# A change to a kernel

A Trainium2 kernel in raw Bass. Each change is traced through the code before it is run; then its result is given, and at the end why.

## The inputs

From the reference program:

~~~python
kernel_name = 'mk_recurrent_d2_jaxref_r8_0e0e1d'
~~~

The reference program's inputs, by name, type and shape:

~~~text
L0_attn_x: float32 [4, 1024, 128]
L0_attn_Wk: float32 [128, 128]
L0_attn_Wq: float32 [128, 128]
L0_attn_Wv: float32 [128, 128]
L0_attn_Wa: float32 [128, 128]
L0_attn_Wb: float32 [128, 128]
L0_ffn_w1_w: float32 [512, 128]
L0_ffn_w1_s: float32 [512]
L0_ffn_w2_w: float32 [512, 128]
L0_ffn_w2_s: float32 [512]
L0_ffn_h1_w: float32 [512, 512]
L0_ffn_h1_s: float32 [512]
L0_ffn_h2_w: float32 [512, 512]
L0_ffn_h2_s: float32 [512]
L0_ffn_w3_w: float32 [128, 512]
L0_ffn_w3_s: float32 [128]
L1_attn_Wq: float32 [128, 512]
L1_attn_bq: float32 [512]
L1_attn_Wk: float32 [128, 512]
L1_attn_bk: float32 [512]
L1_attn_Wv: float32 [128, 512]
L1_attn_bv: float32 [512]
L1_attn_Wo: float32 [512, 128]
L1_attn_bo: float32 [128]
L1_attn_alpha: float32 [8, 64]
L1_attn_aug_param: float32 [1, 8, 64]
L1_attn_ln_scale: float32 [128]
L1_attn_ln_bias: float32 [128]
L1_ffn_W_qkv: float32 [128, 384]
L1_ffn_b_qkv: float32 [384]
L1_ffn_W_gate: float32 [128, 8]
L1_ffn_b_gate: float32 [8]
L1_ffn_W_experts: float32 [8, 128, 128]
L1_ffn_b_experts: float32 [8, 128]
~~~

## The kernel

This version passes the check below. Parts that the changes do not touch are left out, as marked.

~~~python
from contextlib import ExitStack
import concourse.bass as bass
from concourse import mybir
ALU = mybir.AluOpType
ACT = mybir.ActivationFunctionType
F32 = mybir.dt.float32
F32R = mybir.dt.float32r
I32 = mybir.dt.int32
AX = mybir.AxisListType
P = 128
B, S, D = 4, 1024, 128
NT = S // P
CH = 512
NCH = S // CH
TPC = CH // P
HID = 512
KM = HID // P
H1, HD1 = 8, 64
HM, HDM = 16, 8
GH = 4
NG = HM // GH
E = 8
QUAD = 32
LN_EPS, LN1_EPS = 1e-5, 1e-6
SAFE = 40.0
UNITS = NG * NT * GH
G_EXP_AT = 20
NORM = NT + 6
SETUP = NORM + GH + 17
L1_BANKS = ((2, 4), (2, 6))
H_BANKS = ((0, 1, 2, 3), (4, 5, 6, 7))
W3_BANKS, GT_BANKS = (0, 4), (1, 7)
MQ_BANKS = (4, 5, 0, 1)
STK_BANKS = (4, 6)
L1_BESIDE = (1, 3, 4, 5)
ON_BANKS = (6, 7, 2, 3)
EX_BANKS = (0, 2, 6)
_W1, _H1, _H2, _W3 = (0, 1), (2, 3, 4, 5), (6, 7, 8, 9), (10,)
W_BLOCKS = _W1 + _W1 + _H1 + _H1 + _H2 + _H2[:3] + _W3 + _H2[3:] + _W3
COL = {}
_at = 0
for _name, _n in (("w1s", KM), ("w2s", KM), ("h1s", KM), ("h2s", KM), ("w3s", 1), ("bq", KM), ("bk", KM),
                  ("bv", KM), ("aug", KM), ("alpha", KM), ("mbq", 1), ("mbk", 1), ("row24", 1)):
    COL[_name] = _at
    _at += _n
NCOL = _at
CI, CO, CHD, CBM, CSEL, CMASK = 0, 128, 256, 288, 304, 816
NCST = 816 + NT * E
FW1, FW2, FH1, FH2, FW3 = 0, HID, 2 * HID, 2 * HID + KM * HID, 2 * HID + 2 * KM * HID
NFW = FW3 + KM * D
LQ, LK, LV, LM, LE, LG = 0, HID, 2 * HID, 3 * HID, 3 * HID + 3 * D, 3 * HID + 3 * D + E * D
NLW = LG + E
class Signal:
    def __init__(self, ctx, nc, name, per, start=0):
        self.sem, self.per, self.name, self.given = ctx.enter_context(nc.semaphore(name)), per, name, 0
        self.start = start
    def at(self, b, k):
        return b * self.per + k + self.start
    def check(self):
        assert self.given == self.per, (self.name, self.given, self.per)
def build_program(nc, x, fw, lw, aw, wo, cst, cols, rows, bexp, out):
    with ExitStack() as ctx:
        def sb(name, shape, dt=F32):
            return ctx.enter_context(nc.sbuf_tensor(name, shape, dt))
        def sem(name):
            return ctx.enter_context(nc.semaphore(name))
        def sig(name, per=1, start=0):
            return Signal(ctx, nc, name, per, start)
# ... lines 69 to 87 left out
        spl = sb("spl", [P, 4, S], F32R)
        big = sb("big", [P, 2, 4, S])
        kz = sb("kz", [P, GH, S], F32R)
        hid = sb("hid", [P, 2, 2, KM, CH], F32R)
        wk = sb("wk", [P, 4 * S])
        vaug = sb("vaug", [P, NT * HM * (HDM + 1) + QUAD])
        st = sb("st", [P, NT * 18])
        sm = sb("sm", [P, 12, NT * E])
        mx = sb("mx", [P, NT])
        negT = sb("negT", [NT, P], F32R)
        ct = sb("ct", [NT * E, P])
        bias_m = sb("bias_m", [P, HM])
# ... lines 100 to 102 left out
        bn = st[:, 0:NT * 6].rearrange("p (t k) -> p t k", k=6)
        lnw = st[:, NT * 6:NT * 10].rearrange("p (k t) -> p k t", k=4)
        mean, var, rstd, half, mean1, var1, rstd1, shift1 = (st[:, NT * i:NT * (i + 1)] for i in range(10, 18))
        xn0 = big[:, 1, 2, :].rearrange("p (t d) -> p t d", d=D)
        xnv = xn[:, :].rearrange("p (t d) -> p t d", d=D)
        att, g2, fin, moe = (big[:, 0, i, :].rearrange("p (t d) -> p t d", d=D) for i in range(4))
        def hidden(buf, part, kk):
            if buf < 2:
                return hid[:, buf, part, kk, :]
            return spl[:, 2 * part + kk // 2, (kk % 2) * CH:(kk % 2 + 1) * CH]
        s_nat = wk[:, 0:S]
        act32 = [wk[:, S + i * CH:S + (i + 1) * CH] for i in range(3)]
        uaug = wk[:, S + 3 * CH:S + 3 * CH + NT * (D + 1)].rearrange("p (t n) -> p t n", n=D + 1)
        negrow = spl[0:1, 2, :]
        vaug4 = vaug[:, 0:NT * HM * (HDM + 1)].rearrange("p (t h n) -> p t h n", t=NT, n=HDM + 1)
        q1, v1 = big[:, 0], big[:, 1]
        q_st, k_st = hid[:, 0].rearrange("p a k n -> p (a k n)").rearrange("p (g n) -> p g n", g=NG), \
            hid[:, 1].rearrange("p a k n -> p (a k n)").rearrange("p (g n) -> p g n", g=NG)
        prob = big
        gT = big[:, 0, 0, :]
        ps = ctx.enter_context(nc.psum_tensor("ps", [P, 8, CH], F32))
        wblk_in = [sig("wblk_in%d" % i, 8 * len(W_BLOCKS)) for i in range(2)]
        wblk_used = sig("wblk_used", len(W_BLOCKS), 1)
        loaded, bexp_in = sem("loaded"), sem("bexp_in")
        setup_v, setup_a, setup_p = sem("setup_v"), sem("setup_a"), sem("setup_p")
        half_set = sem("half_set")
        x_in = sig("x_in", 16)
        chain = sig("chain", 181, 1)
        xT_mm, x_hi, x_lo = sig("xT_mm", 4, 2), sig("x_hi", 4, 2), sig("x_lo", 4, 2)
        r_mm, r_hi, r_lo = sig("r_mm", 2), sig("r_hi", 2), sig("r_lo", 2)
        u_mm, u_ok = sig("u_mm", 2), sig("u_ok", 2)
        max_mm, row_max = sig("max_mm", NT), sig("row_max", NT)
        maxT, neg_ok, negrow_in = sig("maxT"), sig("neg_ok"), sig("negrow_in", 16)
        l1_mm, l1_act, hid_hi, hid_lo = sig("l1_mm", 16), sig("l1_act", 8), sig("hid_hi", 24), sig("hid_lo", 24)
        sc_mm, sc_exp = sig("sc_mm", 16), sig("sc_exp", 16)
        pv_mm, pv_norm = sig("pv_mm", NT), sig("pv_norm", NT)
        h_mm, h_act = sig("h_mm", 16), sig("h_act", 16)
        w3_mm, w3_act, gnat_mm, res_ok = sig("w3_mm", 2), sig("w3_act", 2), sig("gnat_mm", 2), sig("res_ok", 2)
        ln_ok, var_ok, rstd_ok = sig("ln_ok", 2), sig("var_ok", 3), sig("rstd_ok", 3)
        var1_ok, rstd1_ok, stats1_ok, xn0_ok = sig("var1_ok"), sig("rstd1_ok"), sig("stats1_ok"), sig("xn0_ok")
        qs_ok, gate_in, o_ok, sum_ok = sig("qs_ok", 8), sig("gate_in"), sig("o_ok", 2), sig("sum_ok", 2)
        qk_mm, q_copy, prod_ok = sig("qk_mm", 16), sig("q_copy", 8), sig("prod_ok", 8)
        hs_mm, hs_sub, hs_exp, attn_ok = sig("hs_mm", 2), sig("hs_sub"), sig("hs_exp"), sig("attn_ok")
        v_mm, v_copy, bc_mm, u1_ok = sig("v_mm", 8), sig("v_copy", 8), sig("bc_mm", 8), sig("u1_ok", 8)
# ... lines 147 to 161 left out
        stored = sig("stored", 32, 1)
        def col(name, k=0):
            return cols_sb[:, COL[name] + k:COL[name] + k + 1]
        def up(signal, ins, n=1):
            signal.given += n
            return ins.then_inc(signal.sem, n)
# ... lines 168 to 180 left out
        def var_terms(tiles):
            tl = slice(tiles[0], tiles[-1] + 1)
            return lnw[:, 2, tl], lnw[:, 3, tl]
        block = ctx.enter_context(nc.Block())
        @block.sync
        def _(sp):
            def load_x(i):
                return sp.dma_start(xnext[:, :, :], x[bass.ds(i, 1)].rearrange("o (t p) d -> p (o t) d", p=P))
# ... lines 189 to 193 left out
            sp.dma_start(bigf[:, 0:NFW], fw).then_inc(loaded, 16)
            sp.dma_start(wk[:, 0:NLW], lw).then_inc(loaded, 16)
            sp.dma_start(wo_sb[:, :], wo).then_inc(loaded, 16)
            sp.dma_start(rows_sb[:, :], rows).then_inc(loaded, 16)
# ... lines 198 to 202 left out
            def weight_blocks(b, first, last):
                for n_ in range(first, last):
                    if n_ >= 2:
                        sp.wait_ge(wblk_used.sem, wblk_used.at(b, n_ - 1))
                    else:
                        sp.wait_ge(wblk_used.sem, wblk_used.at(b, 0))
                    at = W_BLOCKS[n_] * HID
                    sp.dma_start(wblk[:, n_ % 2, :], fw[:, at:at + HID]).then_inc(wblk_in[n_ % 2].sem, 16)
            with sp.Fori(0, B) as b:
                with sp.If(wide > 0):
                    weight_blocks(b, 0, 2)
                sp.wait_ge(neg_ok.sem, neg_ok.at(b, 1))
                up(negrow_in, sp.dma_start(negrow[:, :].bitcast(F32), negT[:, :].bitcast(F32)), 16)
                with sp.If(wide > 0):
# ... lines 217 to 228 left out
        def _(v):
            n = [0]
            def done(ins):
                ins.then_inc(setup_v, 1)
                n[0] += 1
            done(v.memset(bexp_sb[:, :], 0.0))
            v.wait_ge(x_in.sem, 16)
            layer_norm_stats(v, done, lambda: v.wait_ge(setup_v, n[0]), xnext, range(NT), mean1, LN_EPS)
            v.tensor_tensor(var1, *var_terms(range(NT)), ALU.add).then_inc(var1_ok.sem, 1)
            v.wait_ge(rstd1_ok.sem, 1)
            v.scalar_tensor_tensor(shift1, mean1, -1.0, rstd1, ALU.mult, ALU.mult).then_inc(stats1_ok.sem, 1)
            v.wait_ge(loaded, 16 * 7)
            bigf = big[:, :, :, :].rearrange("p a g n -> p (a g n)")
# ... lines 242 to 268 left out
            v.wait_ge(setup_p, 3)
            done(v.tensor_scalar(iflag[:, 0:1], ps[:, 2, 0:1], 0.0, None, ALU.is_gt))
            v.wait_ge(setup_v, NORM + GH + 17)
            for c in range(NCH):
                v.wait_ge(x_hi.sem, c + 1)
                v.tensor_tensor(xt_lo[:, c * CH:(c + 1) * CH], ps[:, 4 + c, :], xt_hi[:, c * CH:(c + 1) * CH].bitcast(F32),
                                ALU.subtract).then_inc(x_lo.sem, 1)
            with v.Fori(0, B) as b:
                k = [0]
                def step(ins):
                    k[0] += 1
                    up(chain, ins)
                def own(but=0):
                    v.wait_ge(chain.sem, chain.at(b, k[0] - but))
                def normalise(src, dst, tiles):
                    for t in tiles:
                        ins = v.tensor_scalar(dst[:, t, :], src[:, t, :], mean[:, t:t + 1], rstd[:, t:t + 1],
                                              ALU.subtract, ALU.mult)
                        if t < tiles[-1]:
                            step(ins)
                    return ins
                def split_rest(lo, hi, bank, c, sig_mm, n_mm, sig_hi, sig_lo):
                    v.wait_ge(sig_hi.sem, sig_hi.at(b, n_mm))
                    up(sig_lo, v.tensor_tensor(lo[:, c * CH:(c + 1) * CH], ps[:, bank, :],
                                               hi[:, c * CH:(c + 1) * CH].bitcast(F32), ALU.subtract))
                def split_hidden(n_, buf, m):
                    src = act32[n_ % 3]
                    up(hid_hi, v.tensor_copy(hidden(buf, 0, m), src))
                    v.wait_ge(hid_hi.sem, hid_hi.at(b, n_ + 1))
                    up(hid_lo, v.tensor_tensor(hidden(buf, 1, m), src, hidden(buf, 0, m).bitcast(F32), ALU.subtract))
                own()
                v.wait_ge(fin_ok.sem, fin_ok.at(b, 0))
                for c in range(NCH):
                    split_rest(spl[:, 1], spl[:, 0], 2 + c, c, r_mm, c + 1, r_hi, r_lo)
                def row_maximum(t):
                    v.wait_ge(max_mm.sem, max_mm.at(b, t + 1))
                    bank = 6 if t % 2 == 0 else 0
                    up(row_max, v.tensor_reduce(mx[:, t:t + 1], ps[:, bank:bank + 2, :], AX.XY, ALU.max))
                for t in range(NT):
                    row_maximum(t)
                step(v.memset(uaug[:, :, D:D + 1], 1.0))
                v.wait_ge(maxT.sem, maxT.at(b, 1))
                up(neg_ok, v.tensor_scalar(negT[:, :], ps[0:NT, 6, 0:P], -1.0, None, ALU.mult))
                def gate_unit(c, m):
                    n_ = c * KM + m
                    v.wait_ge(l1_mm.sem, l1_mm.at(b, 2 * n_ + 2))
                    v.wait_ge(l1_act.sem, l1_act.at(b, n_ + 1))
                    h_ = act32[n_ % 3]
                    step(v.scalar_tensor_tensor(h_, ps[:, L1_BANKS[c][m % 2] + 1, :], col("w2s", m), h_, ALU.mult, ALU.mult))
                    own()
                    split_hidden(n_, 2 * c, m)
                def act_units(first, first_hid, buf):
                    for m in range(KM):
                        v.wait_ge(h_act.sem, h_act.at(b, first + m + 1))
                        split_hidden(first_hid + m, buf, m)
                def residual(c):
                    v.wait_ge(gnat_mm.sem, gnat_mm.at(b, c + 1))
                    own()
                    sl = slice(c * CH, (c + 1) * CH)
                    step(v.tensor_tensor(s_nat[:, sl], s_nat[:, sl], ps[:, GT_BANKS[c], :], ALU.mult))
                    own()
                    flat = lambda a_: a_[:, :, :].rearrange("p t d -> p (t d)")[:, sl]
                    up(res_ok, v.tensor_tensor(flat(xres), flat(xnext), s_nat[:, sl], ALU.add))
                    v.wait_ge(res_ok.sem, res_ok.at(b, c + 1))
                for m in range(KM):
                    gate_unit(0, m)
                for t in range(NT):
                    v.wait_ge(pv_mm.sem, pv_mm.at(b, t + 1))
                    o = ps[:, 4 + t % 2, 0:D + 1]
                    step(v.reciprocal(mrow[:, 0:1], o[:, D:D + 1]))
                    own()
                    up(pv_norm, v.tensor_scalar(s_nat[:, t * D:(t + 1) * D], o[:, 0:D], mrow[:, 0:1], None, ALU.mult))
                    v.wait_ge(pv_norm.sem, pv_norm.at(b, t + 1))
                    if t in L1_BESIDE:
                        gate_unit(1, L1_BESIDE.index(t))
                act_units(0, 8, 1)
                act_units(4, 12, 0)
                act_units(8, 16, 2)
                def block_norm(c):
                    tiles = range(c * TPC, (c + 1) * TPC)
                    layer_norm_stats(v, step, own, xres, tiles, mean, LN_EPS)
                    up(var_ok, v.tensor_tensor(var[:, tiles[0]:tiles[-1] + 1], *var_terms(tiles), ALU.add))
                    v.wait_ge(rstd_ok.sem, rstd_ok.at(b, c + 1))
                    up(ln_ok, normalise(xres, xnv, tiles))
                residual(0)
                block_norm(0)
                act_units(12, 20, 1)
                split_rest(xt_lo, xt_hi, 6, 0, xT_mm, 1, x_hi, x_lo)
                residual(1)
                block_norm(1)
                def products(c):
                    for m in range(KM):
                        u = c * KM + m
                        v.wait_ge(qk_mm.sem, qk_mm.at(b, 2 * u + 2))
                        v.wait_ge(q_copy.sem, q_copy.at(b, u + 1))
                        up(prod_ok, v.scalar_tensor_tensor(wk[:, u * CH:(u + 1) * CH], ps[:, 2 * (u % 3) + 1, :], col("bk", m),
                                                           q1[:, m, c * CH:(c + 1) * CH], ALU.add, ALU.mult))
                products(0)
                split_rest(xt_lo, xt_hi, 7, 1, xT_mm, 2, x_hi, x_lo)
                products(1)
                w3d = lambda i: sm[:, i, :].rearrange("p (t e) -> p t e", e=E)
                over_e = lambda i: sm[:, i, 0:NT].unsqueeze(2).broadcast_to([P, NT, E])
                def softmax8_shift(src, shifted):
                    step(v.tensor_reduce(sm[:, 0, 0:NT], src, AX.X, ALU.max))
                    own()
                    up(shifted, v.tensor_tensor(w3d(1), src, over_e(0), ALU.subtract))
                def softmax8_divide(exp_done):
                    v.wait_ge(exp_done.sem, exp_done.at(b, 1))
                    step(v.tensor_reduce(sm[:, 3, 0:NT], w3d(2), AX.X, ALU.add))
                    own()
                    step(v.reciprocal(sm[:, 4, 0:NT], sm[:, 3, 0:NT]))
                    own()
                    return v.tensor_tensor(w3d(5), w3d(2), over_e(4), ALU.mult)
                v.wait_ge(hs_mm.sem, hs_mm.at(b, 2))
                step(v.tensor_copy(sm[:, 6, :].rearrange("p (c n) -> p c n", c=2), ps[:, 6:8, 0:TPC * H1]))
                own()
                softmax8_shift(w3d(6), hs_sub)
                for i in range(4):
                    j, c = i // 2, i % 2
                    v.wait_ge(mq_hi.sem, mq_hi.at(b, i + 1))
                    up(mq_lo, v.scalar_tensor_tensor(spl[:, 2 * j + 1, c * CH:(c + 1) * CH], ps[:, MQ_BANKS[i], :],
                                                     col(("mbq", "mbk")[j]), spl[:, 2 * j, c * CH:(c + 1) * CH].bitcast(F32),
                                                     ALU.add, ALU.subtract))
                    if c == 1:
                        step(v.tensor_reduce(qk_max[:, j:j + 1], spl[:, 2 * j, :].bitcast(F32), AX.X, ALU.max,
                                             apply_absolute_value=True))
                    if i == 1:
                        up(attn_ok, softmax8_divide(hs_exp))
                own()
                step(v.scalar_tensor_tensor(qk_max[:, 2:3], qk_max[:, 0:1], -1.002 / HDM ** 0.5, qk_max[:, 1:2],
                                            ALU.mult, ALU.mult))
                own()
                up(bnd_in, v.tensor_scalar(sm[:, 7, 0:HM], cst_sb[:, CBM:CBM + HM], qk_max[:, 2:3], None, ALU.mult))
                for c in range(NCH):
                    v.wait_ge(mv_mm.sem, mv_mm.at(b, c + 1))
# ... lines 404 to 418 left out
                def load_kz(g4, g):
                    rg = slice(QUAD * g, QUAD * (g + 1))
                    up(kz_ok, v.tensor_copy(kz[rg, g, :], k_st[rg, g4, :].bitcast(F32)))
# ... lines 422 to 439 left out
                with v.If(need_max > 0):
                    for gt in range(NG * NT):
                        g4, t = gt // NT, gt % NT
                        for g in range(GH):
# ... lines 444 to 447 left out
                            v.tensor_reduce(mbuf[:, QUAD * g + 3 * HDM:QUAD * g + 3 * HDM + 1],
                                            ps[:, (0 if n_ % 2 == 0 else 2):(2 if n_ % 2 == 0 else 4), :],
                                            AX.XY, ALU.max, negate=True).then_inc(gen_mx.sem, 1)
                        v.wait_ge(gen_T.sem, gen_T.at(b, gt + 1))
                        qs = q_st[:, g4, t * P:(t + 1) * P]
                        v.tensor_tensor(qs, qs.bitcast(F32), ps[:, 6 + gt % 2, 0:P], ALU.add).then_inc(gen_add.sem, 1)
                with v.Else():
                    v.sem_inc(gen_mx.sem, gen_mx.per)
# ... lines 456 to 518 left out
                def finish_sum(c):
                    tl = slice(c * TPC, (c + 1) * TPC)
                    v.wait_ge(ex_ok.sem, ex_ok.at(b, (c + 1) * TPC))
                    own()
                    up(sum_ok, v.tensor_tensor(att[:, tl, :], att[:, tl, :], moe[:, tl, :], ALU.add))
                def finish(c):
                    tl = slice(c * TPC, (c + 1) * TPC)
                    v.wait_ge(g2_ok.sem, g2_ok.at(b, c + 1))
                    step(v.tensor_tensor(g2[:, tl, :], g2[:, tl, :], xnv[:, tl, :], ALU.mult))
                    own()
                    up(fin_ok, v.tensor_tensor(fin[:, tl, :], g2[:, tl, :], xres[:, tl, :], ALU.add))
# ... lines 530 to 549 left out
        def _(g_):
            g_.memset(half, -0.5).then_inc(half_set, 1)
            g_.memset(big[:, 1, 3, :], 0.0).then_inc(half_set, 1)
            g_.wait_ge(half_set, 2)
            g_.wait_ge(var1_ok.sem, 1)
# ... lines 555 to 571 left out
        def _(a):
            def normalise_next(signal):
                for t in range(NT):
                    ins = a.activation(xn0[:, t, :], xnext[:, t, :], ACT.Identity, bias=shift1[:, t:t + 1],
                                       scale=rstd1[:, t:t + 1])
                ins.then_inc(signal, 1)
# ... lines 578 to 587 left out
            with a.Fori(0, B) as b:
                def split_head(hi, bank, c, sig_mm, n_mm, sig_hi):
                    a.wait_ge(sig_mm.sem, sig_mm.at(b, n_mm))
                    up(sig_hi, a.activation(hi[:, c * CH:(c + 1) * CH], ps[:, bank, :], ACT.Copy))
                for c in range(NCH):
                    split_head(spl[:, 0], 2 + c, c, r_mm, c + 1, r_hi)
                for c in range(NCH):
                    a.wait_ge(u_mm.sem, u_mm.at(b, c + 1))
                    up(u_ok, a.activation(uaug[:, c * TPC:(c + 1) * TPC, 0:D],
                                          ps[:, 4 + c, :].rearrange("p (t d) -> p t d", d=D), ACT.Copy))
                def silu_units(c):
                    for m in range(KM):
                        u = c * KM + m
                        a.wait_ge(l1_mm.sem, l1_mm.at(b, 2 * u + 1))
                        n_ = u
                        if n_ >= 3:
                            a.wait_ge(hid_lo.sem, hid_lo.at(b, n_ - 2))
                        up(l1_act, a.activation(act32[n_ % 3], ps[:, L1_BANKS[c][m % 2], :], ACT.Silu, scale=col("w1s", m)))
                def gelu_units(first, first_hid, name, banks):
                    for m in range(KM):
                        n_ = first_hid + m
                        a.wait_ge(h_mm.sem, h_mm.at(b, first + m + 1))
                        a.wait_ge(hid_lo.sem, hid_lo.at(b, n_ - 2))
                        up(h_act, a.activation(act32[n_ % 3], ps[:, banks[m], :], ACT.Gelu, scale=col(name, m)))
                def silu_g(c):
                    a.wait_ge(w3_mm.sem, w3_mm.at(b, c + 1))
                    up(w3_act, a.activation(gT[:, c * CH:(c + 1) * CH], ps[:, W3_BANKS[c], :], ACT.Silu, scale=col("w3s")))
                silu_units(0)
                a.wait_ge(fin_ok.sem, fin_ok.at(b, 0))
                a.wait_ge(stored.sem, stored.at(b, 0))
                for n_ in range(2 * NT):
                    h, jt = n_ // NT, n_ % NT
                    a.wait_ge(sc_mm.sem, sc_mm.at(b, n_ + 1))
                    up(sc_exp, a.activation(big[:, h, jt // 2, (jt % 2) * CH:(jt % 2 + 1) * CH],
                                            ps[:, (0, 1, 6, 7)[n_ % 4], :], ACT.Exp))
                silu_units(1)
                for c in range(NCH):
                    gelu_units(c * KM, 8 + c * KM, "h1s", H_BANKS[c])
                gelu_units(8, 16, "h2s", H_BANKS[0])
                silu_g(0)
                gelu_units(12, 20, "h2s", H_BANKS[1])
                split_head(xt_hi, 6, 0, xT_mm, 1, x_hi)
                silu_g(1)
                def q_units(c):
                    for m in range(KM):
                        u = c * KM + m
                        a.wait_ge(qk_mm.sem, qk_mm.at(b, 2 * u + 1))
                        up(q_copy, a.activation(q1[:, m, c * CH:(c + 1) * CH], ps[:, 2 * (u % 3), :], ACT.Identity,
                                                bias=col("bq", m)))
                a.wait_ge(gnat_mm.sem, gnat_mm.at(b, 2))
                q_units(0)
                split_head(xt_hi, 7, 1, xT_mm, 2, x_hi)
                q_units(1)
                for i in range(4):
                    j, c = i // 2, i % 2
                    a.wait_ge(mq_mm.sem, mq_mm.at(b, i + 1))
                    up(mq_hi, a.activation(spl[:, 2 * j, c * CH:(c + 1) * CH], ps[:, MQ_BANKS[i], :], ACT.Identity,
                                           bias=col(("mbq", "mbk")[j])))
                    if i == 1:
                        a.wait_ge(hs_sub.sem, hs_sub.at(b, 1))
                        up(hs_exp, a.activation(sm[:, 2, :], sm[:, 1, :], ACT.Exp, scale=HD1 ** -0.5))
                for u in range(NCH * KM):
                    c, m = u // KM, u % KM
                    a.wait_ge(v_mm.sem, v_mm.at(b, u + 1))
# ... lines 652 to 657 left out
                    if j == 0:
                        up(stk_ok, a.activation(dst, src, ACT.Copy))
                    else:
                        up(stk_ok, a.activation(dst, src, ACT.Identity, bias=col("row24")))
                    if u >= 2:
                        a.wait_ge(z_ok.sem, z_ok.at(b, u - 1))
# ... lines 664 to 694 left out
        def _(t_):
            def mm(out_, lhsT, rhs, start, stop, **kw):
                return t_.matmul(out_, lhsT, rhs, start=start, stop=stop, **kw)
            def split3(out_, l_hi, l_lo, r_hi_, r_lo_, start=True, stop=True):
                mm(out_, l_hi, r_hi_, start, False)
                mm(out_, l_hi, r_lo_, False, False)
                return mm(out_, l_lo, r_hi_, False, stop)
            def full2(out_, w, r_hi_, r_lo_, start=True, stop=True):
                mm(out_, w, r_hi_.bitcast(F32), start, False)
                return mm(out_, w, r_lo_.bitcast(F32), False, stop)
            def transposes(src, bank, c):
                for i in range(TPC):
                    ins = t_.transpose(ps[:, bank, i * P:(i + 1) * P], src[:, c * TPC + i, :], ident)
                ins.then_inc(xT_mm.sem, 1)
            t_.wait_ge(loaded, 16 * 7)
            waT, wkk, wq, wv, wbT = (xn[:, i * D:(i + 1) * D] for i in range(5))
            mm(ps[:, 0, 0:D], waT, wkk, True, True).then_inc(setup_p, 1)
            mm(ps[:, 1, D:2 * D], wv, wbT, True, True)
            t_.wait_ge(setup_v, NORM + GH + 14)
            mm(ps[:, 1, 0:D], wq, xn[:, 5 * D:6 * D], True, True).then_inc(setup_p, 1)
            mm(ps[:, 2, 0:1], ones, flags[:, 0:1], True, True).then_inc(setup_p, 1)
            t_.wait_ge(xn0_ok.sem, 1)
            for c in range(NCH):
# ... lines 718 to 722 left out
            with t_.Fori(0, B) as b:
                def xT(c):
                    return xt_hi[:, c * CH:(c + 1) * CH], xt_lo[:, c * CH:(c + 1) * CH]
                def tok(t):
                    return xt_hi[:, t * P:(t + 1) * P], xt_lo[:, t * P:(t + 1) * P]
                def lwp(at, n=P):
                    return lw_hi[:, at:at + n], lw_lo[:, at:at + n]
                t_.wait_ge(ex_ok.sem, ex_ok.at(b, 0))
                for c in range(NCH):
                    t_.wait_ge(x_lo.sem, x_lo.at(b, c - 1))
                    up(r_mm, split3(ps[:, 2 + c, :], gh_hi[:, 0:D], gh_lo[:, 0:D], *xT(c)))
                def row_scores(t):
                    bank = 6 if t % 2 == 0 else 0
                    if t >= 2:
                        t_.wait_ge(row_max.sem, row_max.at(b, t - 1))
                    for c in range(NCH):
                        ins = mm(ps[:, bank + c, :], spl[:, 0, t * P:(t + 1) * P], xT(c)[0], True, True)
                    ins.then_inc(max_mm.sem, 1)
                t_.wait_ge(r_hi.sem, r_hi.at(b, 2))
                for t in range(NT):
# ... lines 743 to 748 left out
                def block_wait(n_):
                    s_ = wblk_in[n_ % 2]
                    t_.wait_ge(s_.sem, s_.at(b, 16 * (n_ // 2 + 1)))
                def l1_unit(c, m, general):
                    if m >= 2:
                        t_.wait_ge(hid_hi.sem, hid_hi.at(b, KM * c + m - 1))
                    if general and m == 0:
                        block_wait(2 * c)
                        block_wait(2 * c + 1)
                    for i, base in enumerate((FW1, FW2)):
                        bank = ps[:, L1_BANKS[c][m % 2] + i, :]
                        w = slice(base + m * P, base + (m + 1) * P)
                        if general:
                            ins = full2(bank, wblk[:, i, m * P:(m + 1) * P], *xT(c))
                        else:
                            mm(bank, fw_sb[:, w], xT(c)[0], True, False)
                            ins = mm(bank, fw_sb[:, w], xT(c)[1], False, True)
                        ins.then_inc(l1_mm.sem, 1)
                    if general and m == KM - 1:
                        t_.drain().then_inc(wblk_used.sem, 2)
                def dense(base, width, buf, banks, first_hid, general, block, signal, mcount, between=None, shift=0):
                    for kk in range(KM):
                        if shift and kk == KM - 1:
                            block = block + shift
                        t_.wait_ge(hid_lo.sem, hid_lo.at(b, first_hid + kk + 1))
                        if general and (mcount > 1 or kk == 0):
                            block_wait(block + kk)
                        for m in range(mcount):
                            w = slice(base + kk * width + m * P, base + kk * width + (m + 1) * P)
                            o_ = ps[:, banks[m], :]
                            h_hi, h_lo = hidden(buf, 0, kk), hidden(buf, 1, kk)
                            if general:
                                at = kk * D if mcount == 1 else m * P
                                ins = full2(o_, wblk[:, (block + kk * (mcount > 1)) % 2, at:at + P], h_hi, h_lo, kk == 0, kk == KM - 1)
                            else:
                                mm(o_, fw_sb[:, w], h_hi, kk == 0, False)
                                ins = mm(o_, fw_sb[:, w], h_lo, False, kk == KM - 1)
                            if kk == KM - 1:
                                ins.then_inc(signal.sem, 1)
                        if general and (mcount > 1 or kk == KM - 1):
                            t_.drain().then_inc(wblk_used.sem, 1)
                        if between and kk == KM - 2:
                            between()
                def first_layer(general):
                    t_.wait_ge(r_lo.sem, r_lo.at(b, 2))
                    l1_unit(0, 0, general)
                    row_scores(4)
                    t_.wait_ge(u_ok.sem, u_ok.at(b, 2))
                    l1_unit(0, 1, general)
                    for t in range(5, NT):
                        row_scores(t)
                    t_.wait_ge(row_max.sem, row_max.at(b, NT))
                    t_.transpose(ps[0:NT, 6, 0:P], mx[:, :], ident).then_inc(maxT.sem, 1)
                    l1_unit(0, 2, general)
                    l1_unit(0, 3, general)
                with t_.If(wide > 0):
                    first_layer(True)
                with t_.Else():
                    first_layer(False)
                t_.wait_ge(neg_ok.sem, neg_ok.at(b, 1))
                t_.wait_ge(negrow_in.sem, negrow_in.at(b, 16))
                for n_ in range(2 * NT):
                    h, jt = n_ // NT, n_ % NT
                    if n_ >= 4:
                        t_.wait_ge(sc_exp.sem, sc_exp.at(b, n_ - 3))
                    bank = ps[:, (0, 1, 6, 7)[n_ % 4], :]
                    split3(bank, *tok(jt), spl[:, 0, h * CH:(h + 1) * CH], spl[:, 1, h * CH:(h + 1) * CH], True, False)
                    up(sc_mm, mm(bank, ones_r[:, :], negrow[:, h * CH:(h + 1) * CH], False, True))
                def g_transposes(c):
                    t_.wait_ge(w3_act.sem, w3_act.at(b, c + 1))
                    for i in range(TPC):
                        ins = t_.transpose(ps[:, GT_BANKS[c], i * P:(i + 1) * P], gT[:, c * CH + i * P:c * CH + (i + 1) * P], ident)
                    ins.then_inc(gnat_mm.sem, 1)
                def attend(t):
                    if t >= 2:
                        t_.wait_ge(pv_norm.sem, pv_norm.at(b, t - 1))
                    h = t // TPC
                    if t % TPC == 0:
                        t_.wait_ge(sc_exp.sem, sc_exp.at(b, (h + 1) * NT))
                    for jt in range(NT):
                        at = (jt % 2) * CH + (t % TPC) * P
                        ins = mm(ps[:, 4 + t % 2, 0:D + 1], big[:, h, jt // 2, at:at + P], uaug[:, jt, :], jt == 0, jt == NT - 1)
                    ins.then_inc(pv_mm.sem, 1)
                def mlp_rest(general):
                    t_.wait_ge(hid_hi.sem, hid_hi.at(b, KM))
                    for t in range(NT):
                        attend(t)
                        if t == L1_BESIDE[0]:
                            t_.wait_ge(sc_exp.sem, sc_exp.at(b, 2 * NT))
                        if t in L1_BESIDE:
                            l1_unit(1, L1_BESIDE.index(t), general)
                    t_.wait_ge(hid_hi.sem, hid_hi.at(b, 2 * KM))
                    dense(FH1, HID, 0, H_BANKS[0], 0, general, 4, h_mm, KM)
                    t_.wait_ge(pv_norm.sem, pv_norm.at(b, NT))
                    dense(FH1, HID, 2, H_BANKS[1], 4, general, 8, h_mm, KM)
                    t_.wait_ge(h_act.sem, h_act.at(b, 4))
                    dense(FH2, HID, 1, H_BANKS[0], 8, general, 12, h_mm, KM)
                    t_.wait_ge(h_act.sem, h_act.at(b, 8))
                    dense(FH2, HID, 0, H_BANKS[1], 12, general, 16, h_mm, KM,
                          between=lambda: dense(FW3, D, 2, W3_BANKS[0:1], 16, general, 19, w3_mm, 1), shift=1)
                    g_transposes(0)
                    dense(FW3, D, 1, W3_BANKS[1:2], 20, general, 21, w3_mm, 1)
                with t_.If(wide > 0):
                    mlp_rest(True)
                with t_.Else():
                    mlp_rest(False)
                t_.wait_ge(ln_ok.sem, ln_ok.at(b, 1))
                transposes(xnv, 6, 0)
                for u in range(NCH * KM):
                    c, m = u // KM, u % KM
                    if u == 2:
                        g_transposes(1)
                    if u == KM:
                        t_.wait_ge(ln_ok.sem, ln_ok.at(b, 2))
                        transposes(xnv, 7, 1)
                    if m == 0:
                        t_.wait_ge(x_lo.sem, x_lo.at(b, 1 + c))
                    if u >= 3:
                        t_.wait_ge(prod_ok.sem, prod_ok.at(b, u - 2))
                    for i, base in enumerate((LQ, LK)):
                        up(qk_mm, split3(ps[:, 2 * (u % 3) + i, :], *lwp(base + m * P), *xT(c)))
                for s_ in (wblk_used, pv_mm, l1_mm, h_mm, w3_mm, gnat_mm, maxT, max_mm):
                    s_.given = s_.per
                def head_scores(c):
                    t_.wait_ge(prod_ok.sem, prod_ok.at(b, KM * (c + 1)))
                    for i in range(TPC):
                        for m in range(KM):
                            ins = mm(ps[:, 6 + c, i * H1:(i + 1) * H1], wk[:, (c * KM + m) * CH + i * P:(c * KM + m) * CH + (i + 1) * P],
                                     cst_sb[:, CHD + m * H1:CHD + (m + 1) * H1], m == 0, m == KM - 1)
                    up(hs_mm, ins)
                head_scores(0)
                head_scores(1)
                for i in range(4):
                    j, c = i // 2, i % 2
                    up(mq_mm, split3(ps[:, MQ_BANKS[i], :], *lwp(LM + j * D), *xT(c)))
                for t in range(NT):
                    ins = split3(ps[:, 2 + t // TPC, (t % TPC) * D:(t % TPC + 1) * D], *tok(t), *lwp(LM + 2 * D, D))
                    if t % TPC == TPC - 1:
                        up(mv_mm, ins)
                for t in range(NT):
                    if t == 0:
                        t_.wait_ge(hs_sub.sem, hs_sub.at(b, 1))
                    ins = split3(ps[:, 6, t * E:(t + 1) * E], *tok(t), *lwp(LG, E))
                up(gate_mm, ins)
                attn3 = sm[:, 5, :].rearrange("p (t h) -> p t h", h=H1)
                def spread(u):
                    c, m = u // KM, u % KM
                    if u >= 2:
                        t_.wait_ge(u1_ok.sem, u1_ok.at(b, u - 1))
                    for i in range(TPC):
                        for j in range(P // HD1):
                            w = attn3[:, c * TPC + i, 2 * m + j:2 * m + j + 1].broadcast_to([P, HD1])
                            ins = mm(ps[HD1 * j:HD1 * (j + 1), 2 + u % 2, i * P:(i + 1) * P], w, ident, True, True)
                    up(bc_mm, ins)
                def stack(i):
                    g4, j = i // 2, i % 2
                    if i >= 2:
                        t_.wait_ge(stk_ok.sem, stk_ok.at(b, i - 1))
                    rg = slice(QUAD * g4, QUAD * (g4 + 1))
                    for c in range(NCH):
                        bank = ps[:, STK_BANKS[j] + c, :]
                        mm(bank, sel_r[rg, 2 * j * P:(2 * j + 1) * P], spl[rg, 2 * j, c * CH:(c + 1) * CH], True, False)
                        ins = mm(bank, sel_r[rg, (2 * j + 1) * P:(2 * j + 2) * P], spl[rg, 2 * j + 1, c * CH:(c + 1) * CH], False, True)
                    up(stk_mm, ins)
                def out_projection(c):
                    t_.wait_ge(z_ok.sem, z_ok.at(b, KM * (c + 1)))
                    for i in range(TPC):
                        for m in range(KM):
                            ins = mm(ps[:, 4 + c, i * D:(i + 1) * D], wk[:, m * S + c * CH + i * P:m * S + c * CH + (i + 1) * P],
                                     wo_sb[:, m * D:(m + 1) * D], m == 0, m == KM - 1)
                    up(o_mm, ins)
                def v_unit(u):
                    c, m = u // KM, u % KM
                    if u >= 2:
                        t_.wait_ge(v_copy.sem, v_copy.at(b, u - 1))
                    up(v_mm, split3(ps[:, u % 2, :], *lwp(LV + m * P), *xT(c)))
# ... lines 925 to 967 left out
                def m_scores(u):
                    g4, jt, g = u // (NT * GH), (u // GH) % NT, u % GH
                    if u >= 3:
                        t_.wait_ge(ms_exp.sem, ms_exp.at(b, u - 2))
                    if jt == 0:
                        t_.wait_ge(kz_ok.sem, kz_ok.at(b, g4 * GH + g + 1))
                    for c in range(NCH):
                        ins = mm(ps[:, (0, 2, 6)[u % 3] + c, :], kz[:, g, jt * P:(jt + 1) * P],
                                 q_st[:, g4, c * CH:(c + 1) * CH], True, True)
                    up(ms_mm, ins)
                def m_values(gj, c):
                    g4, jt = gj // NT, gj % NT
                    if c == 0:
                        t_.wait_ge(ms_exp.sem, ms_exp.at(b, GH * (gj + 1)))
                        if gj == 0:
                            t_.wait_ge(o_ok.sem, o_ok.at(b, 2))
                        if jt == 0 and g4:
                            t_.wait_ge(oT_ok.sem, oT_ok.at(b, g4))
                    for g in range(GH):
                        ins = mm(ps[QUAD * g:QUAD * (g + 1), 4 + c, :], vaug[:, (jt * HM + g4 * GH + g) * (HDM + 1):(jt * HM + g4 * GH + g) * (HDM + 1) + QUAD],
                                 prob[:, jt % 2, g, c * CH:(c + 1) * CH], jt == 0, jt == NT - 1)
                    up(mp_mm, ins)
                def expert_unit(t):
                    if t == 1:
                        t_.wait_ge(att_ok.sem, att_ok.at(b, NT))
                    if t >= 3:
                        t_.wait_ge(ex_ok.sem, ex_ok.at(b, t - 2))
                    for c in range(2):
                        ins = split3(ps[:, EX_BANKS[t % 3] + c, :], *tok(t), *lwp(LE + c * CH, CH))
                    up(ex_mm, ins)
                def to_natural(t):
                    if t >= 4:
                        t_.wait_ge(att_ok.sem, att_ok.at(b, t - 3))
                    for g4 in range(NG):
                        ins = t_.transpose(ps[:, ON_BANKS[t % 4], g4 * P:(g4 + 1) * P], wk[:, g4 * S + t * P:g4 * S + (t + 1) * P], ident)
                    up(oN_mm, ins)
# ... lines 1004 to 1032 left out
def kernel(**inputs):
# ... lines 1034 to 1037 left out
    def blocks(wT):
        k_, n_ = wT.shape
        return np.ascontiguousarray(wT.reshape(k_ // P, P, n_).transpose(1, 0, 2)).reshape(P, -1)
    def column(vec):
        return np.ascontiguousarray(vec.reshape(-1, P).T)
# ... lines 1043 to 1077 left out
    args = [nc.dram_tensor(n, a.shape, mybir.dt.from_np(a.dtype), kind="ExternalInput").ap() for n, a in arrays.items()]
    args.append(nc.dram_tensor("out_0", (B, S, D), F32, kind="ExternalOutput").ap())
# ... lines 1080 to 1083 left out
~~~

## The check

Each version is built for the chip and then run in the instruction-level simulator with its race detector on. The run must end, and the outputs must be finite and agree with the reference within bounds. A version can fail by a data race, a semaphore race, a deadlock, NaN or inf, wrong values, a read of memory that it has not written, or a refusal by the build. The simulator fills memory that was never written with NaN and refuses most reads of bytes that still belong to an earlier tile.

## Change 1, to the kernel above

~~~diff
--- before.py
+++ after.py
@@ -32,7 +32,7 @@
 W3_BANKS, GT_BANKS = (0, 4), (1, 7)
 MQ_BANKS = (4, 5, 0, 1)
 STK_BANKS = (4, 6)
-L1_BESIDE = (1, 3, 4, 5)
+PV_BANKS = (4, 5, 4, 5, 2, 3, 2, 3)
 ON_BANKS = (6, 7, 2, 3)
 EX_BANKS = (0, 2, 6)
 _W1, _H1, _H2, _W3 = (0, 1), (2, 3, 4, 5), (6, 7, 8, 9), (10,)
@@ -115,6 +115,7 @@
         uaug = wk[:, S + 3 * CH:S + 3 * CH + NT * (D + 1)].rearrange("p (t n) -> p t n", n=D + 1)
         negrow = spl[0:1, 2, :]
         vaug4 = vaug[:, 0:NT * HM * (HDM + 1)].rearrange("p (t h n) -> p t h n", t=NT, n=HDM + 1)
+        prods = [wk[:, (2 + u) * CH % (4 * S):(2 + u) * CH % (4 * S) + CH] for u in range(NCH * KM)]
         q1, v1 = big[:, 0], big[:, 1]
         q_st, k_st = hid[:, 0].rearrange("p a k n -> p (a k n)").rearrange("p (g n) -> p g n", g=NG), \
             hid[:, 1].rearrange("p a k n -> p (a k n)").rearrange("p (g n) -> p g n", g=NG)
@@ -300,15 +301,6 @@
                 v.wait_ge(fin_ok.sem, fin_ok.at(b, 0))
                 for c in range(NCH):
                     split_rest(spl[:, 1], spl[:, 0], 2 + c, c, r_mm, c + 1, r_hi, r_lo)
-                def row_maximum(t):
-                    v.wait_ge(max_mm.sem, max_mm.at(b, t + 1))
-                    bank = 6 if t % 2 == 0 else 0
-                    up(row_max, v.tensor_reduce(mx[:, t:t + 1], ps[:, bank:bank + 2, :], AX.XY, ALU.max))
-                for t in range(NT):
-                    row_maximum(t)
-                step(v.memset(uaug[:, :, D:D + 1], 1.0))
-                v.wait_ge(maxT.sem, maxT.at(b, 1))
-                up(neg_ok, v.tensor_scalar(negT[:, :], ps[0:NT, 6, 0:P], -1.0, None, ALU.mult))
                 def gate_unit(c, m):
                     n_ = c * KM + m
                     v.wait_ge(l1_mm.sem, l1_mm.at(b, 2 * n_ + 2))
@@ -317,6 +309,17 @@
                     step(v.scalar_tensor_tensor(h_, ps[:, L1_BANKS[c][m % 2] + 1, :], col("w2s", m), h_, ALU.mult, ALU.mult))
                     own()
                     split_hidden(n_, 2 * c, m)
+                def row_maximum(t):
+                    v.wait_ge(max_mm.sem, max_mm.at(b, t + 1))
+                    bank = 6 if t % 2 == 0 else 0
+                    up(row_max, v.tensor_reduce(mx[:, t:t + 1], ps[:, bank:bank + 2, :], AX.XY, ALU.max))
+                for t in range(NT - 1):
+                    row_maximum(t)
+                gate_unit(0, 0)
+                row_maximum(NT - 1)
+                step(v.memset(uaug[:, :, D:D + 1], 1.0))
+                v.wait_ge(maxT.sem, maxT.at(b, 1))
+                up(neg_ok, v.tensor_scalar(negT[:, :], ps[0:NT, 6, 0:P], -1.0, None, ALU.mult))
                 def act_units(first, first_hid, buf):
                     for m in range(KM):
                         v.wait_ge(h_act.sem, h_act.at(b, first + m + 1))
@@ -330,17 +333,18 @@
                     flat = lambda a_: a_[:, :, :].rearrange("p t d -> p (t d)")[:, sl]
                     up(res_ok, v.tensor_tensor(flat(xres), flat(xnext), s_nat[:, sl], ALU.add))
                     v.wait_ge(res_ok.sem, res_ok.at(b, c + 1))
-                for m in range(KM):
-                    gate_unit(0, m)
-                for t in range(NT):
+                def divide(t):
                     v.wait_ge(pv_mm.sem, pv_mm.at(b, t + 1))
-                    o = ps[:, 4 + t % 2, 0:D + 1]
+                    o = ps[:, PV_BANKS[t], 0:D + 1]
                     step(v.reciprocal(mrow[:, 0:1], o[:, D:D + 1]))
                     own()
                     up(pv_norm, v.tensor_scalar(s_nat[:, t * D:(t + 1) * D], o[:, 0:D], mrow[:, 0:1], None, ALU.mult))
                     v.wait_ge(pv_norm.sem, pv_norm.at(b, t + 1))
-                    if t in L1_BESIDE:
-                        gate_unit(1, L1_BESIDE.index(t))
+                for m in range(1, KM):
+                    gate_unit(0, m)
+                for m in range(KM):
+                    divide(m)
+                    gate_unit(1, m)
                 act_units(0, 8, 1)
                 act_units(4, 12, 0)
                 act_units(8, 16, 2)
@@ -350,22 +354,28 @@
                     up(var_ok, v.tensor_tensor(var[:, tiles[0]:tiles[-1] + 1], *var_terms(tiles), ALU.add))
                     v.wait_ge(rstd_ok.sem, rstd_ok.at(b, c + 1))
                     up(ln_ok, normalise(xres, xnv, tiles))
+                def product(u):
+                    c, m = u // KM, u % KM
+                    v.wait_ge(qk_mm.sem, qk_mm.at(b, 2 * u + 2))
+                    v.wait_ge(q_copy.sem, q_copy.at(b, u + 1))
+                    up(prod_ok, v.scalar_tensor_tensor(prods[u], ps[:, 2 * (u % 3) + 1, :], col("bk", m),
+                                                       q1[:, m, c * CH:(c + 1) * CH], ALU.add, ALU.mult))
+                for i in range(2):
+                    divide(4 + i)
+                act_units(12, 20, 1)
                 residual(0)
                 block_norm(0)
-                act_units(12, 20, 1)
+                divide(6)
+                divide(7)
                 split_rest(xt_lo, xt_hi, 6, 0, xT_mm, 1, x_hi, x_lo)
+                product(0)
                 residual(1)
                 block_norm(1)
-                def products(c):
-                    for m in range(KM):
-                        u = c * KM + m
-                        v.wait_ge(qk_mm.sem, qk_mm.at(b, 2 * u + 2))
-                        v.wait_ge(q_copy.sem, q_copy.at(b, u + 1))
-                        up(prod_ok, v.scalar_tensor_tensor(wk[:, u * CH:(u + 1) * CH], ps[:, 2 * (u % 3) + 1, :], col("bk", m),
-                                                           q1[:, m, c * CH:(c + 1) * CH], ALU.add, ALU.mult))
-                products(0)
+                for u in range(1, KM):
+                    product(u)
                 split_rest(xt_lo, xt_hi, 7, 1, xT_mm, 2, x_hi, x_lo)
-                products(1)
+                for u in range(KM, 2 * KM):
+                    product(u)
                 w3d = lambda i: sm[:, i, :].rearrange("p (t e) -> p t e", e=E)
                 over_e = lambda i: sm[:, i, 0:NT].unsqueeze(2).broadcast_to([P, NT, E])
                 def softmax8_shift(src, shifted):
@@ -626,8 +636,8 @@
                 gelu_units(8, 16, "h2s", H_BANKS[0])
                 silu_g(0)
                 gelu_units(12, 20, "h2s", H_BANKS[1])
+                silu_g(1)
                 split_head(xt_hi, 6, 0, xT_mm, 1, x_hi)
-                silu_g(1)
                 def q_units(c):
                     for m in range(KM):
                         u = c * KM + m
@@ -792,11 +802,10 @@
                 def first_layer(general):
                     t_.wait_ge(r_lo.sem, r_lo.at(b, 2))
                     l1_unit(0, 0, general)
-                    row_scores(4)
+                    for t in range(4, NT):
+                        row_scores(t)
                     t_.wait_ge(u_ok.sem, u_ok.at(b, 2))
                     l1_unit(0, 1, general)
-                    for t in range(5, NT):
-                        row_scores(t)
                     t_.wait_ge(row_max.sem, row_max.at(b, NT))
                     t_.transpose(ps[0:NT, 6, 0:P], mx[:, :], ident).then_inc(maxT.sem, 1)
                     l1_unit(0, 2, general)
@@ -827,19 +836,19 @@
                         t_.wait_ge(sc_exp.sem, sc_exp.at(b, (h + 1) * NT))
                     for jt in range(NT):
                         at = (jt % 2) * CH + (t % TPC) * P
-                        ins = mm(ps[:, 4 + t % 2, 0:D + 1], big[:, h, jt // 2, at:at + P], uaug[:, jt, :], jt == 0, jt == NT - 1)
+                        ins = mm(ps[:, PV_BANKS[t], 0:D + 1], big[:, h, jt // 2, at:at + P], uaug[:, jt, :], jt == 0, jt == NT - 1)
                     ins.then_inc(pv_mm.sem, 1)
                 def mlp_rest(general):
                     t_.wait_ge(hid_hi.sem, hid_hi.at(b, KM))
-                    for t in range(NT):
-                        attend(t)
-                        if t == L1_BESIDE[0]:
+                    for m in range(KM):
+                        attend(m)
+                        if m == 0:
                             t_.wait_ge(sc_exp.sem, sc_exp.at(b, 2 * NT))
-                        if t in L1_BESIDE:
-                            l1_unit(1, L1_BESIDE.index(t), general)
+                        l1_unit(1, m, general)
+                    t_.wait_ge(hid_hi.sem, hid_hi.at(b, 2 * KM - 1))
+                    dense(FH1, HID, 0, H_BANKS[0], 0, general, 4, h_mm, KM)
+                    t_.wait_ge(pv_norm.sem, pv_norm.at(b, KM))
                     t_.wait_ge(hid_hi.sem, hid_hi.at(b, 2 * KM))
-                    dense(FH1, HID, 0, H_BANKS[0], 0, general, 4, h_mm, KM)
-                    t_.wait_ge(pv_norm.sem, pv_norm.at(b, NT))
                     dense(FH1, HID, 2, H_BANKS[1], 4, general, 8, h_mm, KM)
                     t_.wait_ge(h_act.sem, h_act.at(b, 4))
                     dense(FH2, HID, 1, H_BANKS[0], 8, general, 12, h_mm, KM)
@@ -847,7 +856,12 @@
                     dense(FH2, HID, 0, H_BANKS[1], 12, general, 16, h_mm, KM,
                           between=lambda: dense(FW3, D, 2, W3_BANKS[0:1], 16, general, 19, w3_mm, 1), shift=1)
                     g_transposes(0)
+                    attend(4)
+                    attend(5)
                     dense(FW3, D, 1, W3_BANKS[1:2], 20, general, 21, w3_mm, 1)
+                    attend(6)
+                    attend(7)
+                    g_transposes(1)
                 with t_.If(wide > 0):
                     mlp_rest(True)
                 with t_.Else():
@@ -856,8 +870,8 @@
                 transposes(xnv, 6, 0)
                 for u in range(NCH * KM):
                     c, m = u // KM, u % KM
-                    if u == 2:
-                        g_transposes(1)
+                    if u == 1:
+                        t_.wait_ge(pv_norm.sem, pv_norm.at(b, NT))
                     if u == KM:
                         t_.wait_ge(ln_ok.sem, ln_ok.at(b, 2))
                         transposes(xnv, 7, 1)
@@ -873,7 +887,7 @@
                     t_.wait_ge(prod_ok.sem, prod_ok.at(b, KM * (c + 1)))
                     for i in range(TPC):
                         for m in range(KM):
-                            ins = mm(ps[:, 6 + c, i * H1:(i + 1) * H1], wk[:, (c * KM + m) * CH + i * P:(c * KM + m) * CH + (i + 1) * P],
+                            ins = mm(ps[:, 6 + c, i * H1:(i + 1) * H1], prods[c * KM + m][:, i * P:(i + 1) * P],
                                      cst_sb[:, CHD + m * H1:CHD + (m + 1) * H1], m == 0, m == KM - 1)
                     up(hs_mm, ins)
                 head_scores(0)
~~~

### Trace

1. Hunks in order.
- Constants: `L1_BESIDE` goes and `PV_BANKS = (4, 5, 4, 5, 2, 3, 2, 3)` comes.
- `prods`: eight 512-column slices of `wk`, starting at column 1024 and wrapping.
- Vector: `gate_unit(0, 0)` moves in front of `row_maximum(7)`.
- Vector: `divide(t)` is factored out. Divides 0..3 sit beside `gate_unit(1, m)`, 4 and 5 before `act_units(12, 20, 1)`, 6 and 7 after `block_norm(0)`.
- Vector: `product(u)` replaces `products(c)`; `product(0)` precedes `residual(1)`.
- Scalar: `silu_g(1)` moves in front of `split_head(xt_hi, 6, ...)`.
- Tensor: row scores 4..7 come before the `u_ok` wait; attends 4..7 move into the tail of the MLP; `g_transposes(1)` moves; a `pv_norm` wait is added at u == 1; `hid_hi` waits 7 and 8 are split; `head_scores` reads `prods`.

2. First layer, possible cycle. Does `gate_unit(0, 0)` in front of `row_maximum(7)` block? It needs `l1_mm` 2 and `l1_act` 1. The tensor queue issues `l1_unit(0, 0)` before row scores 4..7, after `r_lo` 2. Silu 0 follows the `u_ok` copies on the scalar queue, whose `u_mm` lies in lines 743 to 748, left out, ahead of `first_layer`. Row scores 7 wait `row_max` 6, given before the gate unit. Then `row_max` 8, the transpose into bank 6, `maxT` and `neg_ok` follow. `l1_unit(0, 2)` needs `hid_hi` 1, already given; `l1_unit(0, 3)` needs `hid_hi` 2 from `gate_unit(0, 1)`, which comes after `neg_ok` and needs `l1_mm` 4 and `l1_act` 2. No cycle.

3. First layer, banks. Row scores alternate 6,7 and 0,1; `l1_unit(0, 0)` uses 2,3; `l1_unit(0, 1)` uses 4,5 after `u_ok` 2. The transpose into bank 6 waits `row_max` 8. These sets are disjoint or guarded. The early gate unit writes `hid[:, 0]`, which held `q_st` in the previous trip; its `l1_mm` wait puts it after the tensor engine's last `m_scores` of that trip, since matmuls complete in program order per the Trainium skill's TensorE page.

4. Attends 0..3. Before attend 0 (bank 4), `hid_hi` 4 shows that `l1_unit(0, 3)` in 4,5 has been read. After attend 0 the wait `sc_exp` 16 frees 6,7 for `l1_unit(1, 1)` and orders every score read of `spl` before `gate_unit(1, 0)` overwrites it. Attend 2 (bank 4) waits `pv_norm` 1; attend 3 (bank 5) waits `pv_norm` 2. `l1_unit(1, 2)` waits `hid_hi` 5 and `l1_unit(1, 3)` waits 6, supplied by divide then gate in the matching order.

5. Is `hid_hi` 7 enough for the first hidden dense? It writes banks 0..3. Banks 2,3 last held `l1_unit(1, 2)`; `hid_hi` 7 is incremented after `own()` in `gate_unit(1, 2)`, which read bank 3 and waited for `l1_act`, the read of bank 2. Banks 0,1 were freed by `sc_exp` 16. The next dense writes 4..7: `pv_norm` 4 covers divides 2 and 3, and `hid_hi` 8 covers 6,7. Enough.

6. Attends 4..7, banks. Attend 4 writes bank 2, last used by the second-layer dense; its gelu read precedes `hid_lo` 19, and the tensor queue waited `hid_lo` 20 inside `between`. Attend 5 writes bank 3, likewise covered. Attend 6 (bank 2) waits `pv_norm` 5, so divide 4 has finished; attend 7 (bank 3) waits `pv_norm` 6. The open dense groups in 4..7 lie in other banks and closed before attend 4, so a `start` clear hits none of them. This matters because the skill's PSUM page says the clear covers a whole bank.

7. Do the probabilities survive to the late attends? Attends 4..7 read `big[:, 1]`, h = 1. Meanwhile `silu_g` writes `gT = big[:, 0, 0, :]`, whose h = 0 data was consumed by attends 0..3. `q_units` writes `big[:, 0]` after `gnat_mm` 2. `v1` follows `v_mm`, later in the tensor queue. `uaug` at columns 2560..3591 is not written until `product(3)`. Nothing printed overwrites either operand.

8. Does `divide(4)` on the vector queue starve somebody? It needs attend 4, behind `w3_act` 1. `silu_g(0)` needs `w3_mm` 1, hence `hid_lo` 20, all given by `act_units(8, 16, 2)` before the divide. On the scalar queue `silu_g(0)` precedes `gelu_units(12, ...)`. The dense at 12 waits `hid_lo` 13..16, also earlier. The last gelu waits `hid_lo` 21, from the first split after divides 4 and 5; its input `h_act` 13 comes from gelu 20, needing only `hid_lo` 18. Then the last w3 dense gets `hid_lo` 24 and bank 4 is free. `g_transposes(1)` waits `w3_act` 2, and `silu_g(1)` needs only that dense. The swap on the scalar queue is required here: `split_head` needs `xT_mm`, which is now behind `g_transposes(1)`, and it does come second.

9. Projection banks. u = 0 uses 0,1: bank 0 read by `silu_g(0)`, bank 1 read by `residual(0)`, ahead of `ln_ok` 1. u = 1 uses 2,3: the added `pv_norm` 8 closes divides 6 and 7. u = 2 uses 4,5: `w3_act` 2 covers bank 4, `hid_lo` 24 covers 5. u = 3 reuses 0,1 and waits `prod_ok` 1. `transposes(xnv, 7, 1)` waits `ln_ok` 2, after `residual(1)` read bank 7. Transposes into bank 6 follow the `hid_lo` 24 wait.

10. Vector order at the end: divides 6, 7, `split_rest` 0, `product(0)`, `residual(1)`. `product(0)` needs `qk_mm` 2 and `q_copy` 1; these need `x_lo` 1 and `gnat_mm` 2, both reachable. u = 3 then has `prod_ok` 1. u = 4 needs `ln_ok` 2 and `x_lo` 2; the latter follows products 1..3, which need u up to 3 only. No loop.

11. `wk` columns of `prods`: u = 0 to 2 at 1024, 1536, 2048 (the `act32` slots); u = 3 to 5 at 2560, 3072, 3584 (`uaug` and the tail); u = 6, 7 at 0 and 512 (`s_nat`). `product(0)` before `residual(1)` therefore spares columns 512..1023. The `act32` readers ended by `hid_lo` 24, which the tensor queue waited for before `qk_mm`. The `uaug` readers ended by `pv_mm` 8. `product(6)` and `product(7)` follow the `res_ok` waits. `head_scores` indexes `prods[c * KM + m]`, the same units as written. The end is 4096, in bounds.

12. Counts: `row_max` 8, `pv_norm` 8, `hid_hi` 24, `prod_ok` 8, and the number of `step` calls is unchanged, so `chain` stays 181. Weight-block order is unchanged. `mrow` reuse is guarded by the `pv_norm` wait in each `divide`.

13. Weighing. No fault was met on the printed lines. The riskiest access is the projection of u = 1 into banks 2,3, read by divides 6 and 7; the `x_lo` 1 wait at u = 0 already puts it after them, and `t_.wait_ge(pv_norm.sem, pv_norm.at(b, NT))` covers them again. What remains is the unseen lines on the pool and sync queues, whose signal order is not altered. The forecast is a pass.

Verdict before the run: it passes the check (chance of passing: 90 in 100).

### Result

The version passed the check.

## Why change 1 passed

A near version deadlocked:

~~~text
DeadlockException: Deadlock detected!
simulate(): machine quiescent with 18 timeline(s) still parked — deadlock:
  Core 0: ACT waits for PE, PE waits for ACT.
  The program has branches, so an instruction said to be still to come may never run.
  Core 0: ACT is stuck at I-2365 (Activation, kernel.py:601): xT_mm (Sem111) is 2 and must be >= 3. PE I-4252 (M
~~~

From that version to this one:

~~~diff
--- before.py
+++ after.py
@@ -637,6 +637,6 @@
                 silu_g(0)
                 gelu_units(12, 20, "h2s", H_BANKS[1])
+                silu_g(1)
                 split_head(xt_hi, 6, 0, xT_mm, 1, x_hi)
-                silu_g(1)
                 def q_units(c):
                     for m in range(KM):
~~~

The easiest place to break was the order of two waits across ScalarE and TensorE. After the change `g_transposes(1)` ends `mlp_rest`, ahead of `transposes(xnv, 6, 0)`. It waits for `w3_act` 2, which only `silu_g(1)` gives. `split_head(xt_hi, 6, 0, xT_mm, 1, x_hi)` waits for `xT_mm`, which `transposes(xnv, 6, 0)` gives. Each queue takes its waits in program order, so `silu_g(1)` must precede `split_head` on ScalarE, and it does. It needs only `w3_mm` 2, from the last W3 `dense`, which TensorE issues before `g_transposes(1)`.

The near version had the two ScalarE lines the other way round. Its message shows ACT stopped with `xT_mm` at 2 and needing 3. That is `xT_mm.at(b, 1)` in the first trip: 0 * 4 + 1 + 2. It says that PE waits for ACT, but the PE line is cut off, so the pair is likely `g_transposes(1)` on `w3_act` 2.

In the kernel before the change the old ScalarE order was safe, because `g_transposes(1)` stood at `u == 2`, after `transposes(xnv, 6, 0)`. The deciding rule comes from the code and the message: a wait must not stand ahead of the increment on which its own producer depends.

On a chip. No chip run of this version is shown, and a pass in the simulator leaves that open.

The trace in hindsight. The forecast was right. Step 8 decided it: it noted that `split_head` needs `xT_mm`, "which is now behind `g_transposes(1)`, and it does come second", which is the order the near version lacked. Step 13 ranked another access as riskiest, the u = 1 projection into banks 2,3; its `pv_norm` 8 wait does cover that, but the `x_lo` 1 wait at u = 0 already does, and the run without the `pv_norm` wait was not run. Step 2 leaned on left-out lines for `u_mm` and the first row scores, and step 13 on the unseen pool and sync lines; the pass settles those doubts for the simulator only.

To carry over. When work on one queue moves ahead of another signal's producer, list the waits and increments of both queues in order, and check that the other queue gives the needed increment before it waits for that later signal.
